# A change to a kernel

A Trainium2 kernel in raw Bass. Each change is traced through the code before it is run; then its result is given, and at the end why.

## The kernel

This version passes the check below. Parts that the changes do not touch are left out, as marked.

~~~python
from contextlib import ExitStack
import concourse.bass as bass
from concourse import mybir
F32 = mybir.dt.float32
F32R = mybir.dt.float32r
BF16 = mybir.dt.bfloat16
I32 = mybir.dt.int32
ALU = mybir.AluOpType
ACT = mybir.ActivationFunctionType
AX = mybir.AxisListType
P = 128
LN_EPS = 1e-5
# ... lines 13 to 18 left out
def adaln_ffn(nc, x_tok, x_tr, cond_w, ids_cond, ids_lora, gamma, beta, w1, b1, w3, b3, base_w, base_w_nat,
              lora_a, lora_bt, lora_b_nat, bias_row, bias_col, scaling, head_w, head_base, gate, branch_w, out):
    NB, _, NTOK, D = x_tok.shape
    KC = D // P
    PAIRS = KC // 2
    S = NTOK * P
# ... lines 25 to 36 left out
    HALF = NB // 2
# ... lines 38 to 44 left out
    def wait(eng, sem, n):
        if isinstance(n, int) and n <= 0:
            return
        eng.wait_ge(sem, n)
    with ExitStack() as ctx:
# ... lines 50 to 62 left out
        def sem(name):
            return ctx.enter_context(nc.semaphore(name))
        PS = ctx.enter_context(nc.psum_tensor("PS", [P, 8, H2], F32))
        T_BANK, O_BANK, LL_BANK, LG_BANK = 4, 6, 6, 7
# ... lines 67 to 69 left out
        xT_hi = sb("xT_hi", [P, KC, S], F32R)
        xT_lo = sb("xT_lo", [P, KC, S], F32R)
# ... lines 72 to 79 left out
        gate_c = sb("gate_c", [P, 4], F32)
# ... lines 81 to 87 left out
        vecs = sa("vecs", [P, 6, D], F32)
# ... lines 89 to 130 left out
        my = [sb(f"my{i}", [P, D], F32)[:, :] for i in range(MIX)]
        mr = [sb(f"mr{i}", [P, D], F32) for i in range(MIX)]
        dg = [sb(f"dg{i}", [P, NR, P], F32) for i in range(2)]
        rest.close()
        part_w.close()
# ... lines 136 to 142 stand in the diff
        st_max, st_inv, st_q, st_T, st_ev = sem("st_max"), sem("st_inv"), sem("st_q"), sem("st_T"), sem("st_ev")
        swst, swld = sem("swst"), sem("swld")
        v_mm, v_sb, v_T, v_hi, v_lo = sem("v_mm"), sem("v_sb"), sem("v_T"), sem("v_hi"), sem("v_lo")
        c_mm, c_sb, c_st = sem("c_mm"), sem("c_sb"), sem("c_st")
        wld = [sem(f"wld{i}") for i in range(PAIRS)]
        whi_done, wlo_done, l0_pair, l0_evac = sem("whi_done"), sem("wlo_done"), sem("l0_pair"), sem("l0_evac")
        ln_step, ln_sqrt, q1_done, q2_done = sem("ln_step"), sem("ln_sqrt"), sem("q1_done"), sem("q2_done")
        t1_done, e1_done, m1_done, o1_done = sem("t1_done"), sem("e1_done"), sem("m1_done"), sem("o1_done")
        t3_done, e3_done, m3_done, o3_done = sem("t3_done"), sem("e3_done"), sem("m3_done"), sem("o3_done")
        g_pre, g_act, g_step = sem("g_pre"), sem("g_act"), sem("g_step")
        xr_ld, xb3_done, x1_done = sem("xr_ld"), sem("xb3_done"), sem("x1_done")
        x1_st = [sem(f"x1_st{t}") for t in range(NTOK)]
        x1n_ld = [sem(f"x1n_ld{t}") for t in range(NTOK)]
        xt_done, xh_done, xl_done = sem("xt_done"), sem("xh_done"), sem("xl_done")
        a_ld, a_hi, a_lo, e_ld, e_hi, e_lo = sem("a_ld"), sem("a_hi"), sem("a_lo"), sem("e_ld"), sem("e_hi"), sem("e_lo")
        ll_done, f_done, ls_done = sem("ll_done"), sem("f_done"), sem("ls_done")
        l1_done, lg_done, y_ev, ss_done = sem("l1_done"), sem("lg_done"), sem("y_ev"), sem("ss_done")
        hd_step, hd_sqrt, hd_exp, xp_step = sem("hd_step"), sem("hd_sqrt"), sem("hd_exp"), sem("xp_step")
        xpT_done, xph_done, xpl_done, br_done = sem("xpT_done"), sem("xph_done"), sem("xpl_done"), sem("br_done")
        xrb_ld, rr_done = sem("xrb_ld"), sem("rr_done")
        y_st = [sem(f"y_st{t}") for t in range(NTOK)]
        r_st = [sem(f"r_st{t}") for t in range(NTOK)]
        sk_step, sk_exp = sem("sk_step"), sem("sk_exp")
        k_step = [sem(f"k_step{i}") for i in range(2)]
        my_ld = [sem(f"my_ld{i}") for i in range(MIX)]
        o_st = [sem(f"o_st{i}") for i in range(MIX)]
        dg_done, pm_done, pm_ev, mx_acc = sem("dg_done"), sem("pm_done"), sem("pm_ev"), sem("mx_acc")
        n_ld = [sem(f"n_ld{i}") for i in range(GROUP)]
        n_st = sem("n_st")
        b_zero = sem("b_zero")
        gate_step, gate_exp = sem("gate_step"), sem("gate_exp")
# ... lines 174 to 184 left out
        def _(sp):
            sp.dma_start(ids[0:1, 0, :], ids_cond).then_inc(ids_ld, 16)
            sp.dma_start(ids[0:1, 1, :], ids_lora).then_inc(ids_ld, 16)
            def load_w(s, pr):
                a = sp.value_load(ids[0:1, 0, bass.ds(s, 1)], min_val=0, max_val=cond_w.shape[0] - 1)
                if s == HALF:
                    sp.wait_ge(wlo_done, pr + 1)
                else:
                    wait(sp, l0_pair, (s - 1) * PAIRS + pr + 1)
                src = cond_w[bass.ds(a, 1), :, 2 * pr:2 * pr + 2, :].rearrange("a p c n -> (a p) c n")
                sp.dma_start(w_raw[pr][:, :, :], src).then_inc(wld[pr], 16)
                xs = x_tr[s:s + 1, :, 2 * pr:2 * pr + 2, :].rearrange("a p c n -> (a p) c n")
                sp.dma_start(x_raw[pr][:, :, :], xs).then_inc(wld[pr], 16)
            def load_base(pr):
                sp.wait_ge(l0_pair, (HALF - 1) * PAIRS + pr + 1)
                sp.dma_start(w_raw[pr][:, :, :], base_w[:, 2 * pr:2 * pr + 2, :]).then_inc(wld[pr], 16)
# ... lines 201 to 213 left out
            def load_xres(s):
                wait(sp, x1_done, NTOK * s)
                sp.dma_start(xres[:, :, :], x_tok[bass.ds(s, 1), :, :, :].rearrange("a p t n -> (a p) t n")).then_inc(xr_ld, 16)
            def store_x1(s, t):
                sp.wait_ge(x1_done, NTOK * s + t + 1)
                sp.dma_start(x1_dram[bass.ds(NTOK * s + t, 1), :, :].rearrange("a p n -> (a p) n"),
                             x1buf[t][:, :]).then_inc(x1_st[t], 16)
            load_stage(0)
            load_stage(1)
            sp.wait_ge(ids_ld, 32)
# ... lines 224 to 250 left out
            load_w(2, 2)
# ... lines 252 to 254 left out
            load_w(2, 3)
            load_nat(6)
            load_nat(7)
            def step_a(s):
                load_w(s + 1, 0)
                load_w(s + 1, 1)
                store_x1(s - 2, 0)
                load_w(s + 1, 2)
                store_x1(s - 2, 1)
                load_w(s + 1, 3)
                load_xres(s - 1)
# ... lines 266 to 279 stand in the diff
                    step_a_base(s)
                else:
                    step_a(s)
            sp.wait_ge(c_sb, 2)
# ... lines 284 to 292 stand in the diff
                sp.dma_start(x1n[t][:, :], x1_dram[bass.ds(NTOK * b + t, 1), :, :].rearrange("a p n -> (a p) n")
                             ).then_inc(x1n_ld[t], 16)
            def load_lora(b):
                a = sp.value_load(ids[0:1, 1, bass.ds(b, 1)], min_val=0, max_val=NA - 1)
                wait(sp, a_lo, b)
                sp.dma_start(a_st[:, :, :], lora_a[bass.ds(a, 1), :, :, :].rearrange("a p c r -> (a p) c r")).then_inc(a_ld, 16)
                wait(sp, e_lo, b)
                for r in (0, 32, 64):
                    sp.dma_start(estage[r:r + RANK, 0:D], lora_bt[bass.ds(a, 1), :, :].rearrange("a r n -> (a r) n")).then_inc(e_ld, 16)
                    sp.dma_start(estage[r:r + RANK, D:D + NH], c_dram[bass.ds(a, 1), :, :].rearrange("a r n -> (a r) n")).then_inc(e_ld, 16)
                    sp.dma_start(e_scale[r:r + RANK, :], scaling[bass.ds(a, 1), :].to_broadcast([RANK, 1])).then_inc(e_ld, 16)
            def load_xr(b):
                for t in range(NTOK):
                    wait(sp, r_st[t], 16 * b)
# ... lines 307 to 318 left out
            def step_b(b, first=False, last=False):
                if not first:
                    store_y(b - 1)
                if not last:
                    for t in range(NTOK):
                        load_x1n(b + 1, t)
                    load_lora(b + 1)
# ... lines 326 to 332 stand in the diff
            store_x1(NB - 2, 1)
            load_xres(NB - 1)
            for t in range(NTOK):
                load_x1n(1, t)
            sp.wait_ge(b_set, 1)
            for r in (RANK, 32 + RANK, 64 + RANK):
                sp.dma_start(estage[r:r + 1, 0:D], bias_row).then_inc(b_ld, 16)
                sp.dma_start(estage[r:r + 1, D:D + NH], cb_dram).then_inc(b_ld, 16)
            sp.dma_start(wbst[:, :, :], branch_w).then_inc(b_ld, 16)
            load_lora(0)
            store_x1(NB - 1, 0)
            store_x1(NB - 1, 1)
# ... lines 345 to 359 left out
            sp.wait_ge(wlo_done, PAIRS)
            for j in range(MIX):
                load_mix(j)
            sp.wait_ge(l1_done, 4 * NB)
# ... lines 364 to 390 left out
        def _(pool):
            nc.gpsimd.memset(ident[:, :], 0.0).then_inc(id_zero, 1)
            pool.wait_ge(id_zero, 1)
            nc.gpsimd.affine_select(out=ident[:, :], in_=ident[:, :], compare_op=ALU.not_equal, fill=1.0,
                                    base=0, pattern=[[-1, P]], channel_multiplier=1).then_inc(id_set, 1)
            def split_lo(pr):
                pool.wait_ge(whi_done, pr + 1)
                nc.gpsimd.tensor_tensor(w_lo[pr][:, :, :], w_raw[pr][:, :, :], w_hi[pr][:, :, :],
                                        ALU.subtract).then_inc(wlo_done, 1)
            def add_b3(s):
# ... lines 401 to 407 stand in the diff
            split_lo(1)
            add_b3(HALF - 2)
            split_lo(2)
            split_lo(3)
            for s in range(HALF - 1, NB):
                add_b3(s)
            def lora_lo(b):
                pool.wait_ge(a_hi, b + 1)
                nc.gpsimd.tensor_tensor(av_lo[:, :, 0:RANK], a_st[:, :, :], av_hi[:, :, 0:RANK],
                                        ALU.subtract).then_inc(a_lo, 1)
# ... lines 418 to 420 left out
        def _(act):
            def split_hi(pr):
                act.wait_ge(wld[pr], 32 * HALF + 16)
                nc.scalar.activation(w_hi[pr][:, :, :], w_raw[pr][:, :, :], ACT.Copy).then_inc(whi_done, 1)
# ... lines 425 to 431 left out
            def evac_l0(s, t):
                act.wait_ge(l0_pair, PAIRS * (s + 1))
                wait(act, t1_done, 4 * (s - 1) + 2 * t + 2)
                nc.scalar.activation(hbuf[t][:, :].rearrange("p (b n) -> p b n", b=2), PS[:, 2 * t:2 * t + 2, :],
                                     ACT.Copy).then_inc(l0_evac, 1)
# ... lines 437 to 440 left out
            def quant1(s, t):
                act.wait_ge(ln_step, LN_OPS * (NTOK * s + t + 1))
                nc.scalar.activation(hbuf[t][:, :], hbuf[t][:, :], ACT.Identity, bias=round_c[:, 0:1],
                                     scale=lnst[:, t, 9:10]).then_inc(q1_done, 1)
# ... lines 445 to 451 left out
            def evac_T(s, t, which):
                done, ev = (t1_done, e1_done) if which == 1 else (t3_done, e3_done)
                if which == 1:
                    wait(act, m3_done, 4 * (s - 1) + 2 * t + 2)
                else:
                    act.wait_ge(m1_done, 4 * s + 2 * t + 2)
                for h in range(2):
                    act.wait_ge(done, 4 * s + 2 * t + h + 1)
                    nc.scalar.activation(qT[t][:, 4 * h:4 * h + 4, :],
                                         PS[:, T_BANK + h, :].rearrange("p (c n) -> p c n", c=4),
                                         ACT.Identity, bias=round_c[:, 1:2]).then_inc(ev, 1)
            act.wait_ge(ones_set, 1)
            for m in range(KC):
                evac_stage(m)
                if m == 3:
                    for v, src in ((V_GAMMA, gamma), (V_BETA, beta)):
# ... lines 468 to 479 stand in the diff
            quant1(0, 0)
            evac_stage(KC + 2)
            evac_stage(KC + 3)
            ln_root(0, 1)
            evac_T(0, 0, 1)
            quant1(0, 1)
            evac_stage(KC + 4)
            evac_stage(KC + 5)
            evac_T(0, 1, 1)
            gelu(0, 0)
            quant2(0, 0)
            gelu(0, 1)
            quant2(0, 1)
            evac_l0(1, 0)
# ... lines 494 to 499 stand in the diff
            def composites_1():
                act.wait_ge(v_mm, KC)
                nc.scalar.activation(vsb[0:NH, :].rearrange("p (b n) -> p b n", b=2), PS[0:NH, O_BANK:O_BANK + 2, :],
                                     ACT.Copy).then_inc(v_sb, 1)
            def composites_2():
                act.wait_ge(c_mm, 2)
                nc.scalar.activation(csb[:, 0, :], PS[:, O_BANK, 0:NH], ACT.Copy).then_inc(c_sb, 1)
                nc.scalar.activation(csb[0:1, 1, :], PS[0:1, O_BANK, NH:2 * NH], ACT.Copy).then_inc(c_sb, 1)
                act.wait_ge(v_T, 1)
# ... lines 509 to 527 stand in the diff
                evac_T(s - 1, 1, 1)
                gelu(s - 1, 0)
                quant2(s - 1, 0)
                if s == HALF - 1:
# ... lines 532 to 549 stand in the diff
                nc.scalar.activation(av_hi[:, :, 0:RANK], a_st[:, :, :], ACT.Copy).then_inc(a_hi, 1)
            def stack_hi(b):
                act.wait_ge(e_ld, 16 * 9 * (b + 1))
                wait(act, l1_done, 4 * b)
                wait(act, lg_done, b)
                nc.scalar.activation(es[0:LZ, :], estage[:, :], ACT.Copy, scale=e_scale[:, 0:1]).then_inc(e_hi, 1)
            def evac_ll(b):
                act.wait_ge(ll_done, b + 1)
                nc.scalar.activation(fbuf[:, :], PS[:, LL_BANK, 0:S], ACT.Copy)
                nc.scalar.activation(ls[0:RANK, :], PS[0:RANK, LL_BANK, 0:S], ACT.Copy)
                nc.scalar.activation(ls[32:32 + RANK, :], PS[0:RANK, LL_BANK, 0:S], ACT.Copy).then_inc(f_done, 1)
            def evac_y(b, t):
                for h in range(2):
                    act.wait_ge(l1_done, 4 * b + 2 * t + h + 1)
                    wait(act, y_st[t], 16 * b)
                    nc.scalar.activation(y[t][:, h * H2:(h + 1) * H2], PS[:, 2 * t + h, :], ACT.Copy).then_inc(y_ev, 1)
# ... lines 566 to 571 left out
            def head_exp(b):
                act.wait_ge(hd_step, HD_OPS * b + 11)
                nc.scalar.activation(hp[:, :, :, :], sm[:, :, :, :], ACT.Exp).then_inc(hd_exp, 1)
            def evac_xp(b):
                act.wait_ge(xpT_done, b + 1)
# ... lines 577 to 588 stand in the diff
            evac_T(NB - 1, 1, 1)
            for t in range(NTOK):
                gelu(NB - 1, t)
                quant2(NB - 1, t)
            for t in range(NTOK):
                evac_T(NB - 1, t, 3)
            def step_b(b, first=False, last=False):
# ... lines 596 to 601 left out
                if not last:
                    lora_hi(b + 1)
                    evac_xT(b + 1, 0)
# ... lines 605 to 611 left out
            nc.scalar.activation(wb_hi[:, :, :], wbst[:, :, :], ACT.Copy).then_inc(wb_split, 1)
            lora_hi(0)
            def exponentials(g):
                act.wait_ge(sk_step, SK_OPS * g + 2)
                nc.scalar.activation(hres[g][:, :, :, :], skz[:, :, :, :], ACT.Exp, scale=INV_TAU).then_inc(sk_exp, 1)
# ... lines 617 to 619 left out
                nc.scalar.activation(hres[g][:, :, :, :], hres[g][:, :, :, :], ACT.Exp).then_inc(sk_exp, 1)
# ... lines 621 to 628 left out
            def diagonals(k):
                g, j = (0, k) if k < GROUP else (1, k - GROUP + BY_DVE)
                wait(act, pm_done, k - 1)
# ... lines 632 to 636 left out
            def evac_mix(k):
# ... lines 638 to 640 left out
                nc.scalar.activation(to[:, :].rearrange("p (b n) -> p b n", b=2), PS[:, b:b + 2, :], ACT.Copy).then_inc(pm_ev, 1)
# ... lines 642 to 656 left out
        def _(pe):
            pe.wait_ge(id_set, 1)
            def l0(s, pr):
                pe.wait_ge(wld[pr], 32 * s + 32 + (16 if s >= HALF else 0))
                if pr == 0:
                    wait(pe, l0_evac, NTOK * s)
                for c in range(2):
                    for t in range(NTOK):
                        for h in range(2):
                            mm = pe.matmul(PS[:, 2 * t + h, :], x_raw[pr][:, c, t * P:(t + 1) * P],
                                           w_raw[pr][:, c, h * H2:(h + 1) * H2],
                                           start=(pr == 0 and c == 0), stop=(pr == PAIRS - 1 and c == 1))
                mm.then_inc(l0_pair, 1)
            def stage_T(m):
                pe.wait_ge(st_q, m + 1)
                for h in range(2):
                    if m == KC + 4:
                        pe.wait_ge(e1_done, h + 1)
                    elif m == KC + 6:
                        pe.wait_ge(e1_done, 2 + h + 1)
                    else:
                        wait(pe, st_ev, 2 * (m - 1) + h + 1)
                    for c in range(4):
                        tr = pe.transpose(PS[:, T_BANK + h, c * P:(c + 1) * P],
                                          stage[m][:, (4 * h + c) * P:(4 * h + c + 1) * P], ident[:, :])
                    tr.then_inc(st_T, 1)
            def t_bank_free(s, t, which, h):
                if which == 1 and s == 0:
# ... lines 685 to 691 stand in the diff
                elif which == 1:
                    wait(pe, e3_done, 4 * (s - 1) + 2 + h + 1)
                else:
                    pe.wait_ge(e1_done, 4 * s + 2 + h + 1)
            def o_bank_free(s, t, which, h):
                if t == 1:
                    pe.wait_ge(o1_done if which == 1 else o3_done, 4 * s + h + 1)
                elif which == 1:
                    wait(pe, o3_done, 4 * (s - 1) + 2 + h + 1)
                else:
                    pe.wait_ge(o1_done, 4 * s + 2 + h + 1)
            def transposes(s, t, which):
                q, done, src = (q1_done, t1_done, hbuf) if which == 1 else (q2_done, t3_done, gbuf)
                pe.wait_ge(q, NTOK * s + t + 1)
                for h in range(2):
                    t_bank_free(s, t, which, h)
                    for c in range(4):
                        tr = pe.transpose(PS[:, T_BANK + h, c * P:(c + 1) * P],
                                          src[t][:, (4 * h + c) * P:(4 * h + c + 1) * P], ident[:, :])
                    tr.then_inc(done, 1)
            def product(s, t, which):
                ev, done, wq = (e1_done, m1_done, w1q) if which == 1 else (e3_done, m3_done, w3q)
                pe.wait_ge(ev, 4 * s + 2 * t + 2)
                for h in range(2):
                    o_bank_free(s, t, which, h)
                    for c in range(KC):
                        mm = pe.matmul(PS[:, O_BANK + h, :], qT[t][:, c, :], wq[:, c, h * H2:(h + 1) * H2],
                                       start=(c == 0), stop=(c == KC - 1))
                    mm.then_inc(done, 1)
# ... lines 721 to 740 left out
            def composites_1():
                pe.wait_ge(misc_ld, 5 * 16)
# ... lines 743 to 762 left out
            def step_a(s):
                transposes(s - 2, 0, 3)
                l0(s, 0)
                if s == 3:
                    composites_2()
                    l0(s, 1)
                    pe.wait_ge(c_sb, 2)
                    pe.wait_ge(v_lo, 1)
                product(s - 2, 0, 3)
                transposes(s - 2, 1, 3)
                if s != 3:
                    l0(s, 1)
                product(s - 2, 1, 3)
                transposes(s - 1, 0, 1)
                l0(s, 2)
# ... lines 778 to 793 stand in the diff
                        tr = pe.transpose(PS[:, T_BANK + h, c * P:(c + 1) * P],
                                          x1n[t][:, (4 * h + c) * P:(4 * h + c + 1) * P], ident[:, :])
                    tr.then_inc(xt_done, 1)
            def low_and_heads(b):
                pe.wait_ge(xl_done, 4 * b + 4)
                pe.wait_ge(a_lo, b + 1)
                if isinstance(b, int) and b == 0:
                    pe.wait_ge(o3_done, 4 * NB)
                elif not (isinstance(b, int) and b == 1):
                    pe.wait_ge(rr_done, b * NTOK - NTOK)
                for i, (a, xx) in enumerate(((av_hi, xT_hi), (av_lo, xT_hi), (av_hi, xT_lo))):
# ... lines 805 to 808 left out
            def base(b, t, h):
                if isinstance(b, int) and b == 0:
                    pe.wait_ge(l0_evac, NTOK * (NB - 1) + t + 1)
                else:
                    pe.wait_ge(y_ev, b * 4 + (2 * t + h - 3))
                pe.wait_ge(xl_done, 4 * b + 2 * t + 2)
                for c in range(KC):
                    for xx, ws in ((xT_hi, w_hi), (xT_hi, w_lo), (xT_lo, w_hi)):
                        pe.matmul(PS[:, 2 * t + h, :], xx[:, c, t * P:(t + 1) * P],
                                  ws[c // 2][:, c % 2, h * H2:(h + 1) * H2],
                                  start=(c == 0 and xx is xT_hi and ws is w_hi), stop=False)
            def low_rank(b, t, h):
                pe.wait_ge(ls_done, b + 1)
                pe.wait_ge(e_lo, b + 1)
                pe.matmul(PS[:, 2 * t + h, :], ls[:, t * P:(t + 1) * P], es[:, h * H2:(h + 1) * H2],
                          start=False, stop=True).then_inc(l1_done, 1)
            def heads(b):
                wait(pe, xpl_done, b)
# ... lines 827 to 848 left out
            def step_b(b, first=False, last=False):
                base(b, 0, 0)
# ... lines 851 to 853 left out
                base(b, 0, 1)
# ... lines 855 to 858 left out
                base(b, 1, 0)
                low_rank(b, 1, 0)
                heads(b)
                if not last:
                    x_transposes(b + 1, 0)
                base(b, 1, 1)
# ... lines 865 to 883 stand in the diff
                product(NB - 1, t, 3)
            low_and_heads(0)
            for t in range(NTOK):
                for h in range(2):
                    low_rank(0, t, h)
            heads(0)
            x_transposes(1, 0)
            x_transposes(1, 1)
# ... lines 892 to 921 left out
        def _(dve):
            nc.vector.memset(round_c[:, 0:1], ROUND)
            nc.vector.memset(round_c[:, 1:2], -ROUND).then_inc(ones_set, 1)
            nc.vector.memset(av_hi[:, :, :].bitcast(F32), 0.0)
            nc.vector.memset(av_lo[:, :, :].bitcast(F32), 0.0).then_inc(ones_set, 1)
            def quantise_stage(m):
                for u in (m, m + 1):
                    dve.wait_ge(st_ld[u], 16)
                    nc.vector.tensor_reduce(wsc[:, 0, u:u + 1], stage[u][:, :], AX.X, ALU.max,
                                            apply_absolute_value=True).then_inc(st_max, 1)
                for u in (m, m + 1):
                    dve.wait_ge(st_max, 2 * m + 1 + u - m)
                    nc.vector.tensor_scalar(wsc[:, 1, u:u + 1], wsc[:, 0, u:u + 1], 1.0 / QMAX, Q_FLOOR,
                                            ALU.mult, ALU.max).then_inc(st_max, 1)
                for u in (m, m + 1):
                    dve.wait_ge(st_max, 2 * m + 3 + u - m)
                    nc.vector.reciprocal(wsc[:, 2, u:u + 1], wsc[:, 1, u:u + 1]).then_inc(st_inv, 1)
                for u in (m, m + 1):
                    dve.wait_ge(st_inv, u + 1)
                    nc.vector.tensor_scalar(stage[u][:, :], stage[u][:, :], wsc[:, 2, u:u + 1], ROUND,
                                            ALU.mult, ALU.add).then_inc(st_q, 1)
            def layer_norm(s, t):
                k = LN_OPS * (NTOK * s + t)
                h = hbuf[t]
                dve.wait_ge(l0_evac, NTOK * s + t + 1)
                nc.vector.bn_stats(bnst[:, t, 0:6], h[:, 0:H2]).then_inc(ln_step, 1)
                nc.vector.bn_stats(bnst[:, t, 6:12], h[:, H2:D]).then_inc(ln_step, 1)
                dve.wait_ge(ln_step, k + 2)
                nc.vector.memset(lnst[:, t, 10:11], 0.0)
                nc.vector.bn_aggr(lnst[:, t, 0:2], bnst[:, t, :]).then_inc(ln_step, 1)
                dve.wait_ge(ln_step, k + 3)
                nc.vector.tensor_scalar(lnst[:, t, 2:3], lnst[:, t, 1:2], LN_EPS, None, ALU.add).then_inc(ln_step, 1)
                nc.vector.scalar_tensor_tensor(out=h[:, :], in0=h[:, :], scalar=lnst[:, t, 0:1], in1=vecs[:, V_GAMMA, :],
                                               op0=ALU.subtract, op1=ALU.mult).then_inc(ln_step, 1)
                dve.wait_ge(ln_sqrt, NTOK * s + t + 1)
                nc.vector.reciprocal(lnst[:, t, 4:5], lnst[:, t, 3:4]).then_inc(ln_step, 1)
                dve.wait_ge(ln_step, k + 6)
                nc.vector.tensor_scalar(lnst[:, t, 5:6], lnst[:, t, 4:5], lnst[:, t, 4:5], lnst[:, t, 2:3],
                                        ALU.mult, ALU.mult).then_inc(ln_step, 1)
                dve.wait_ge(ln_step, k + 7)
                nc.vector.tensor_scalar(lnst[:, t, 5:6], lnst[:, t, 5:6], -0.5, 1.5, ALU.mult, ALU.add).then_inc(ln_step, 1)
                dve.wait_ge(ln_step, k + 8)
                nc.vector.tensor_scalar(lnst[:, t, 6:7], lnst[:, t, 5:6], lnst[:, t, 4:5], None, ALU.mult).then_inc(ln_step, 1)
                dve.wait_ge(ln_step, k + 9)
                nc.vector.scalar_tensor_tensor(out=h[:, :], in0=h[:, :], scalar=lnst[:, t, 6:7], in1=vecs[:, V_BETA, :],
                                               op0=ALU.mult, op1=ALU.add).then_inc(ln_step, 1)
                dve.wait_ge(ln_step, k + 10)
                nc.vector.tensor_reduce(lnst[:, t, 7:8], h[:, :], AX.X, ALU.max, apply_absolute_value=True).then_inc(ln_step, 1)
                dve.wait_ge(ln_step, k + 11)
                nc.vector.tensor_scalar(lnst[:, t, 8:9], lnst[:, t, 7:8], 1.0 / QMAX, Q_FLOOR,
                                        ALU.mult, ALU.max).then_inc(ln_step, 1)
                dve.wait_ge(ln_step, k + 12)
                nc.vector.reciprocal(lnst[:, t, 9:10], lnst[:, t, 8:9]).then_inc(ln_step, 1)
            def finish_w1(s, t):
                j = NTOK * s + t
                g = gbuf[t]
                wait(dve, t3_done, 4 * (s - 1) + 2 * t + 2)
                for h in range(2):
                    dve.wait_ge(m1_done, 2 * j + h + 1)
                    nc.vector.scalar_tensor_tensor(out=g[:, h * H2:(h + 1) * H2], in0=PS[:, O_BANK + h, :],
                                                   scalar=lnst[:, t, 8:9], in1=vecs[:, V_SW1, h * H2:(h + 1) * H2],
                                                   op0=ALU.mult, op1=ALU.mult).then_inc(o1_done, 1)
                dve.wait_ge(o1_done, 2 * j + 2)
                nc.vector.tensor_tensor(g[:, :], g[:, :], vecs[:, V_B1, :], ALU.add).then_inc(g_pre, 1)
                dve.wait_ge(g_act, j + 1)
                nc.vector.tensor_reduce(q2st[:, t, 0:1], g[:, :], AX.X, ALU.max, apply_absolute_value=True).then_inc(g_step, 1)
                dve.wait_ge(g_step, G_OPS * j + 1)
                nc.vector.tensor_scalar(q2st[:, t, 1:2], q2st[:, t, 0:1], 1.0 / QMAX, Q_FLOOR,
                                        ALU.mult, ALU.max).then_inc(g_step, 1)
                dve.wait_ge(g_step, G_OPS * j + 2)
                nc.vector.reciprocal(q2st[:, t, 2:3], q2st[:, t, 1:2]).then_inc(g_step, 1)
            def finish_w3(s, t):
                j = NTOK * s + t
                wait(dve, x1_st[t], 16 * s)
                for h in range(2):
                    dve.wait_ge(m3_done, 2 * j + h + 1)
                    nc.vector.scalar_tensor_tensor(out=x1buf[t][:, h * H2:(h + 1) * H2], in0=PS[:, O_BANK + h, :],
                                                   scalar=q2st[:, t, 1:2], in1=vecs[:, V_SW3, h * H2:(h + 1) * H2],
                                                   op0=ALU.mult, op1=ALU.mult).then_inc(o3_done, 1)
                dve.wait_ge(o3_done, 2 * j + 2)
                dve.wait_ge(xb3_done, j + 1)
# ... lines 1003 to 1008 stand in the diff
            nc.vector.tensor_scalar(gate_c[:, 1:2], gate_c[:, 2:3], 1.0, None, ALU.add).then_inc(gate_step, 1)
            dve.wait_ge(gate_step, 2)
            nc.vector.reciprocal(gate_c[:, 2:3], gate_c[:, 1:2]).then_inc(gate_step, 1)
# ... lines 1012 to 1032 stand in the diff
                    dve.wait_ge(swld, 32)
                if s == 3:
                    composites()
                finish_w3(s - 2, 0)
# ... lines 1037 to 1051 stand in the diff
                                               in1=es[32:64, :], op0=ALU.mult, op1=ALU.subtract).then_inc(e_lo, 1)
                dve.wait_ge(f_done, b + 1)
                nc.vector.tensor_tensor(ls[LO:LO + RANK, :], PS[0:RANK, LL_BANK, 0:S], ls[0:RANK, :],
                                        ALU.subtract).then_inc(ls_done, 1)
            def softmaxes(b):
# ... lines 1057 to 1063 left out
                nc.vector.tensor_scalar(hd[:, 1, :], hd[:, 0, :], 1.0 / D, RMS_EPS, ALU.mult, ALU.add).then_inc(hd_step, 1)
                n[0] += 1
                dve.wait_ge(hd_sqrt, b + 1)
                link(nc.vector.reciprocal(hd[:, 3, :], hd[:, 2, :]))
                link(nc.vector.tensor_tensor(hd[:, 4, :], hd[:, 3, :], hd[:, 3, :], ALU.mult))
# ... lines 1069 to 1072 left out
                for t in range(NTOK):
                    nc.vector.scalar_tensor_tensor(out=hz[:, t, :], in0=PS[:, LG_BANK, t * NH:(t + 1) * NH],
                                                   scalar=hd[:, 5, t:t + 1], in1=hbase[:, :],
                                                   op0=ALU.mult, op1=ALU.add).then_inc(hd_step, 1)
# ... lines 1077 to 1082 left out
                nc.vector.tensor_tensor(sm[:, :, :, :], hl, smr[:, 0, :].rearrange("p (t k i) -> p t k i", t=NTOK, i=1)
                                        .to_broadcast([P, NTOK, 2, NS]), ALU.subtract).then_inc(hd_step, 1)
# ... lines 1085 to 1092 left out
            def gather(b):
                wait(dve, xpT_done, b)
                for t in range(NTOK):
                    nc.vector.tensor_scalar(xp[t][:, :], y[t][:, 0:C], hp[:, t, 0, 0:1], None, ALU.mult).then_inc(xp_step, 1)
                for r in range(1, NS):
                    for t in range(NTOK):
                        dve.wait_ge(xp_step, 8 * b + 2 * r + t - 1)
                        nc.vector.scalar_tensor_tensor(out=xp[t][:, :], in0=y[t][:, r * C:(r + 1) * C],
                                                       scalar=hp[:, t, 0, r:r + 1], in1=xp[t][:, :],
                                                       op0=ALU.mult, op1=ALU.add).then_inc(xp_step, 1)
            def lo_xp(b):
                dve.wait_ge(xph_done, b + 1)
                nc.vector.tensor_tensor(xpT_lo[:, :, :, :], PS[:, LG_BANK, :].rearrange("p (t c n) -> p t c n", t=NTOK, c=2),
                                        xpT_hi[:, :, :, :], ALU.subtract).then_inc(xpl_done, 1)
            def distribute(b):
                dve.wait_ge(xrb_ld, 16 * NTOK * (b + 1))
                dve.wait_ge(br_done, b + 1)
                for t in range(NTOK):
                    for r in range(NS):
                        ins = nc.vector.scalar_tensor_tensor(out=xr[t][:, r * C:(r + 1) * C], in0=PS[:, LL_BANK, t * C:(t + 1) * C],
                                                             scalar=hp[:, t, 1, r:r + 1], in1=xr[t][:, r * C:(r + 1) * C],
                                                             op0=ALU.mult, op1=ALU.add)
# ... lines 1115 to 1124 stand in the diff
            dve.wait_ge(m1_done, 4 * NB)
            nc.vector.memset(estage[:, :], 0.0)
            nc.vector.memset(e_scale[:, :], 1.0)
            nc.vector.memset(es[:, :].bitcast(F32), 0.0)
# ... lines 1129 to 1135 left out
            nc.vector.tensor_tensor(wb_lo[:, :, :], wbst[:, :, :], wb_hi[:, :, :], ALU.subtract).then_inc(wb_split, 1)
            def rows(v, n):
                return v.rearrange("p t (i o) -> p t i o", o=1).to_broadcast([P, n, NS, NS])
            def cols(v, n):
                return v.rearrange("p t (o j) -> p t o j", o=1).to_broadcast([P, n, NS, NS])
# ... lines 1141 to 1144 left out
            def sinkhorn_start(g):
# ... lines 1146 to 1160 left out
                for i in range(2):
                    nc.vector.tensor_tensor(kmat[i][:, :, :, :], hr[:, chain[i], :, :], cols(ska[:, 1, chain[i], :], HG),
                                            ALU.mult).then_inc(k_step[i], 1)
# ... lines 1164 to 1253 left out
    I = {k: np.asarray(v) for k, v in inputs.items()}
# ... lines 1255 to 1298 left out
~~~

## The check

Each version is built for the chip and then run in the instruction-level simulator with its race detector on. The run must end, and the outputs must be finite and agree with the reference within bounds. A version can fail by a data race, a semaphore race, a deadlock, NaN or inf, wrong values, a read of memory that it has not written, or a refusal by the build. The simulator fills memory that was never written with NaN and refuses most reads of bytes that still belong to an earlier tile.

## Change 1, to the kernel above

~~~diff
--- before.py
+++ after.py
@@ -136,7 +136,7 @@
         ny = [sb_in(ctx, f"ny{i}", [P, D], F32) for i in range(GROUP)]
         nr = [sb_in(ctx, f"nr{i}", [P, D], F32) for i in range(GROUP)]
         hflat = [h[:, :, :, :].rearrange("p t i j -> p (t i j)") for h in hres]
-        vec_ld, ids_ld, ones_set = sem("vec_ld"), sem("ids_ld"), sem("ones_set")
+        vec_ld, bias_ld, ids_ld, ones_set = sem("vec_ld"), sem("bias_ld"), sem("ids_ld"), sem("ones_set")
         id_zero, id_set = sem("id_zero"), sem("id_set")
         misc_ld, wb_split, b_set, b_ld = sem("misc_ld"), sem("wb_split"), sem("b_set"), sem("b_ld")
         st_ld = [sem(f"st_ld{i}") for i in range(ST)]
@@ -266,14 +266,14 @@
             def step_a_base(s):
                 load_base(0)
                 store_x1(s - 2, 0)
+                load_base(1)
                 load_w(s + 1, 0)
-                load_base(1)
                 store_x1(s - 2, 1)
-                load_w(s + 1, 1)
                 load_base(2)
                 load_xres(s - 1)
+                load_w(s + 1, 1)
+                load_base(3)
                 load_w(s + 1, 2)
-                load_base(3)
                 load_w(s + 1, 3)
             for s in range(2, NB - 1):
                 if s + 1 == HALF:
@@ -284,9 +284,6 @@
             sp.dma_start(c_dram.rearrange("a r n -> (a r) n"), csb[:, 0, :]).then_inc(c_st, 16)
             sp.dma_start(cb_dram, csb[0:1, 1, :]).then_inc(c_st, 16)
             sp.wait_ge(c_st, 32)
-            store_x1(NB - 3, 0)
-            store_x1(NB - 3, 1)
-            load_xres(NB - 2)
             def load_x1n(b, t):
                 sp.wait_ge(x1_st[t], b * 16 + 16)
                 wait(sp, xt_done, b * 4 + (2 * t - 2))
@@ -326,7 +323,10 @@
                 if not first:
                     store_r(b - 1)
                 load_xr(b)
-            sp.wait_ge(l0_pair, PAIRS * NB)
+            store_x1(NB - 3, 0)
+            store_x1(NB - 3, 1)
+            load_xres(NB - 2)
+            sp.wait_ge(l0_pair, PAIRS * NB - 1)
             for t in range(NTOK):
                 load_x1n(0, t)
             store_x1(NB - 2, 0)
@@ -401,7 +401,7 @@
                 pool.wait_ge(xr_ld, 16 * (s + 1))
                 for t in range(NTOK):
                     nc.gpsimd.tensor_tensor(xres[:, t, :], xres[:, t, :], vecs[:, V_B3, :], ALU.add).then_inc(xb3_done, 1)
-            pool.wait_ge(vec_ld, 16 * 4)
+            pool.wait_ge(bias_ld, 16 * 2)
             for s in range(HALF - 2):
                 add_b3(s)
             split_lo(0)
@@ -468,12 +468,10 @@
                         act.dma_start(vecs[:, v, :], src.to_broadcast([P, D])).then_inc(vec_ld, 16)
                     act.dma_start(hbase[:, :], head_base.to_broadcast([P, NH])).then_inc(misc_ld, 16)
                     act.dma_start(gate_c[:, 0:1], gate.to_broadcast([P, 1])).then_inc(misc_ld, 16)
-            act.wait_ge(gate_step, 1)
-            nc.scalar.activation(gate_c[:, 2:3], gate_c[:, 1:2], ACT.Exp).then_inc(gate_exp, 1)
             evac_l0(0, 0)
             evac_l0(0, 1)
             for v, src in ((V_B1, b1), (V_B3, b3)):
-                act.dma_start(vecs[:, v, :], src.to_broadcast([P, D])).then_inc(vec_ld, 16)
+                act.dma_start(vecs[:, v, :], src.to_broadcast([P, D])).then_inc(bias_ld, 16)
             ln_root(0, 0)
             evac_stage(KC)
             evac_stage(KC + 1)
@@ -494,6 +492,8 @@
             evac_l0(1, 1)
             evac_stage(KC + 6)
             evac_stage(KC + 7)
+            act.wait_ge(gate_step, 1)
+            nc.scalar.activation(gate_c[:, 2:3], gate_c[:, 1:2], ACT.Exp).then_inc(gate_exp, 1)
             act.dma_start(w24[:, :, :], head_w).then_inc(misc_ld, 16)
             act.dma_start(bcol[:, :], bias_col).then_inc(misc_ld, 16)
             act.dma_start(bnat[:, :], lora_b_nat).then_inc(misc_ld, 16)
@@ -509,19 +509,27 @@
                 act.wait_ge(ones_set, 2)
                 nc.scalar.activation(av_hi[:, :, VC:VC + NH], PS[:, O_BANK + 1, 0:KC * NH].rearrange("p (c n) -> p c n", c=KC),
                                      ACT.Copy).then_inc(v_hi, 1)
+            def evac_xT(b, t):
+                for h in range(2):
+                    act.wait_ge(xt_done, 4 * b + 2 * t + h + 1)
+                    wait(act, l1_done, 4 * (b - 1) + 2 * t + 2)
+                    nc.scalar.activation(xT_hi[:, 4 * h:4 * h + 4, t * P:(t + 1) * P],
+                                         PS[:, T_BANK + h, :].rearrange("p (c n) -> p c n", c=4), ACT.Copy).then_inc(xh_done, 1)
             def step_a(s):
                 if s == 3:
                     composites_1()
                 ln_root(s - 1, 0)
                 evac_T(s - 2, 0, 3)
+                if s == HALF:
+                    split_hi(2)
                 quant1(s - 1, 0)
                 if s == 3:
                     composites_2()
-                if s == HALF:
-                    split_hi(3)
                 ln_root(s - 1, 1)
                 evac_T(s - 2, 1, 3)
                 quant1(s - 1, 1)
+                if s == HALF:
+                    split_hi(3)
                 evac_T(s - 1, 0, 1)
                 if s == HALF - 1:
                     split_hi(0)
@@ -532,18 +540,13 @@
                     split_hi(1)
                 evac_l0(s, 0)
                 evac_l0(s, 1)
+                if s == NB - 1:
+                    evac_xT(0, 0)
+                    evac_xT(0, 1)
                 gelu(s - 1, 1)
                 quant2(s - 1, 1)
-                if s == HALF - 1:
-                    split_hi(2)
             for s in range(2, NB):
                 step_a(s)
-            def evac_xT(b, t):
-                for h in range(2):
-                    act.wait_ge(xt_done, 4 * b + 2 * t + h + 1)
-                    wait(act, l1_done, 4 * (b - 1) + 2 * t + 2)
-                    nc.scalar.activation(xT_hi[:, 4 * h:4 * h + 4, t * P:(t + 1) * P],
-                                         PS[:, T_BANK + h, :].rearrange("p (c n) -> p c n", c=4), ACT.Copy).then_inc(xh_done, 1)
             def lora_hi(b):
                 act.wait_ge(a_ld, 16 * (b + 1))
                 wait(act, ll_done, b)
@@ -577,12 +580,10 @@
                 wait(act, br_done, b)
                 nc.scalar.activation(xpT_hi[:, :, :, :], PS[:, LG_BANK, :].rearrange("p (t c n) -> p t c n", t=NTOK, c=2),
                                      ACT.Copy).then_inc(xph_done, 1)
+            evac_T(NB - 2, 0, 3)
             ln_root(NB - 1, 0)
-            evac_T(NB - 2, 0, 3)
+            quant1(NB - 1, 0)
             evac_T(NB - 2, 1, 3)
-            quant1(NB - 1, 0)
-            evac_xT(0, 0)
-            evac_xT(0, 1)
             evac_T(NB - 1, 0, 1)
             ln_root(NB - 1, 1)
             quant1(NB - 1, 1)
@@ -685,7 +686,7 @@
                     pe.wait_ge(st_ev, 2 * (KC + 3 + 2 * t) + h + 1)
                 elif which == 3 and s == 0 and t == 0:
                     pe.wait_ge(st_ev, 2 * (KC + 7) + h + 1)
-                elif which == 1 and s == NB - 1 and t == 0:
+                elif which == 3 and s == NB - 2 and t == 0:
                     pe.wait_ge(xl_done, 2 + h + 1)
                 elif t == 1:
                     pe.wait_ge(e1_done if which == 1 else e3_done, 4 * s + h + 1)
@@ -778,16 +779,19 @@
                 product(s - 1, 0, 1)
                 transposes(s - 1, 1, 1)
                 l0(s, 3)
+                if s == NB - 1:
+                    x_transposes(0, 0)
+                    x_transposes(0, 1)
                 product(s - 1, 1, 1)
                 if s == 2:
                     composites_1()
-            for s in range(2, NB):
-                step_a(s)
             def x_transposes(b, t):
                 pe.wait_ge(x1n_ld[t], 16 * (b + 1))
                 for h in range(2):
-                    if t == 0 and isinstance(b, int) and b < 2:
-                        pe.wait_ge(e3_done, 4 * (NB - 2 + b) + 2 + h + 1)
+                    if t == 0 and isinstance(b, int) and b == 0:
+                        pe.wait_ge(e1_done, 4 * (NB - 2) + 2 + h + 1)
+                    elif t == 0 and isinstance(b, int) and b == 1:
+                        pe.wait_ge(e3_done, 4 * (NB - 1) + 2 + h + 1)
                     else:
                         pe.wait_ge(xl_done, b * 4 + (2 * t + h - 1))
                     for c in range(4):
@@ -865,19 +869,20 @@
                 low_rank(b, 1, 1)
                 if not last:
                     x_transposes(b + 1, 1)
-            for t in range(NTOK):
-                transposes(NB - 2, t, 3)
-                product(NB - 2, t, 3)
-            x_transposes(0, 0)
-            x_transposes(0, 1)
+            for s in range(2, NB):
+                step_a(s)
             pe.wait_ge(wlo_done, PAIRS)
             base(0, 0, 0)
+            transposes(NB - 2, 0, 3)
+            product(NB - 2, 0, 3)
+            base(0, 0, 1)
+            transposes(NB - 2, 1, 3)
+            product(NB - 2, 1, 3)
             transposes(NB - 1, 0, 1)
             product(NB - 1, 0, 1)
-            base(0, 0, 1)
+            base(0, 1, 0)
             transposes(NB - 1, 1, 1)
             product(NB - 1, 1, 1)
-            base(0, 1, 0)
             base(0, 1, 1)
             for t in range(NTOK):
                 transposes(NB - 1, t, 3)
@@ -1003,6 +1008,17 @@
                 nc.vector.tensor_tensor(x1buf[t][:, :], x1buf[t][:, :], xres[:, t, :], ALU.add).then_inc(x1_done, 1)
             for m in range(0, KC, 2):
                 quantise_stage(m)
+            quantise_stage(KC)
+            quantise_stage(KC + 2)
+            dve.wait_ge(vec_ld, 16 * 2)
+            layer_norm(0, 0)
+            quantise_stage(KC + 4)
+            layer_norm(0, 1)
+            quantise_stage(KC + 6)
+            dve.wait_ge(bias_ld, 16 * 2)
+            dve.wait_ge(swld, 16)
+            finish_w1(0, 0)
+            finish_w1(0, 1)
             dve.wait_ge(misc_ld, 2 * 16)
             nc.vector.tensor_scalar(gate_c[:, 1:2], gate_c[:, 0:1], -1.0, None, ALU.mult).then_inc(gate_step, 1)
             dve.wait_ge(gate_exp, 1)
@@ -1012,21 +1028,16 @@
             dve.wait_ge(gate_step, 3)
             nc.vector.tensor_scalar(gate_c[:, 3:4], gate_c[:, 2:3], -1.0, 1.0, ALU.mult, ALU.add).then_inc(gate_step, 1)
             dve.wait_ge(gate_step, 4)
-            quantise_stage(KC)
-            quantise_stage(KC + 2)
-            dve.wait_ge(vec_ld, 16 * 2)
-            layer_norm(0, 0)
-            quantise_stage(KC + 4)
-            layer_norm(0, 1)
-            quantise_stage(KC + 6)
-            dve.wait_ge(vec_ld, 16 * 4)
-            dve.wait_ge(swld, 16)
-            finish_w1(0, 0)
-            finish_w1(0, 1)
             def composites():
                 dve.wait_ge(v_hi, 1)
                 nc.vector.tensor_tensor(av_lo[:, :, VC:VC + NH], PS[:, O_BANK + 1, 0:KC * NH].rearrange("p (c n) -> p c n", c=KC),
                                         av_hi[:, :, VC:VC + NH], ALU.subtract).then_inc(v_lo, 1)
+            def lo_xT(b, t):
+                for h in range(2):
+                    dve.wait_ge(xh_done, 4 * b + 2 * t + h + 1)
+                    nc.vector.tensor_tensor(xT_lo[:, 4 * h:4 * h + 4, t * P:(t + 1) * P],
+                                            PS[:, T_BANK + h, :].rearrange("p (c n) -> p c n", c=4),
+                                            xT_hi[:, 4 * h:4 * h + 4, t * P:(t + 1) * P], ALU.subtract).then_inc(xl_done, 1)
             def step_a(s):
                 layer_norm(s - 1, 0)
                 if s == 2:
@@ -1037,15 +1048,12 @@
                 layer_norm(s - 1, 1)
                 finish_w3(s - 2, 1)
                 finish_w1(s - 1, 0)
+                if s == NB - 1:
+                    lo_xT(0, 0)
+                    lo_xT(0, 1)
                 finish_w1(s - 1, 1)
             for s in range(2, NB):
                 step_a(s)
-            def lo_xT(b, t):
-                for h in range(2):
-                    dve.wait_ge(xh_done, 4 * b + 2 * t + h + 1)
-                    nc.vector.tensor_tensor(xT_lo[:, 4 * h:4 * h + 4, t * P:(t + 1) * P],
-                                            PS[:, T_BANK + h, :].rearrange("p (c n) -> p c n", c=4),
-                                            xT_hi[:, 4 * h:4 * h + 4, t * P:(t + 1) * P], ALU.subtract).then_inc(xl_done, 1)
             def lo_stacks(b):
                 dve.wait_ge(e_hi, b + 1)
                 nc.vector.scalar_tensor_tensor(out=es[32:64, :], in0=estage[32:64, :], scalar=e_scale[32:64, 0:1],
@@ -1115,10 +1123,8 @@
                     ins.then_inc(rr_done, 1)
             layer_norm(NB - 1, 0)
             finish_w3(NB - 2, 0)
-            lo_xT(0, 0)
+            layer_norm(NB - 1, 1)
             finish_w3(NB - 2, 1)
-            lo_xT(0, 1)
-            layer_norm(NB - 1, 1)
             finish_w1(NB - 1, 0)
             finish_w1(NB - 1, 1)
             dve.wait_ge(l0_pair, PAIRS * NB)
~~~

### Trace

1. Inventory, in diff order.
- `bias_ld` is a new semaphore.
- SP `step_a_base`: base and sample loads are reordered over `w_raw`, `x_raw`, `wld`.
- SP: `store_x1(NB-3, *)` and `load_xres(NB-2)` move below some function definitions; the wait before `load_x1n(0, t)` drops to `PAIRS * NB - 1`.
- Pool and ACT: b1 and b3 loads count on `bias_ld`. The gate Exp moves behind `evac_stage(KC + 7)`.
- ACT: `split_hi(2)` and `split_hi(3)` move within step HALF; `evac_xT(0, *)` moves into step NB-1; the tail is reordered.
- PE: `t_bank_free` clause, `x_transposes` position and waits, `base` interleaving.
- DVE: gate chain after `finish_w1(0, 1)`; `lo_xT(0, *)` moves into step NB-1; the tail is reordered.
The printed indices give PAIRS=4, KC=8, NTOK=2. NB is not printed; NB=8, HALF=4 is used, with HALF=3 checked where it matters.

2. `bias_ld`. Gamma and beta give `vec_ld` 32; DVE waits `vec_ld, 16 * 2`, now the full total. b1 and b3 give `bias_ld` 32; Pool waits 32 before reading V_B3, and DVE waits 32 before `finish_w1` reads V_B1. The Trainium skill's DMA page warns that two DMAs in flight on one semaphore reveal completion only at the full count; both waits are at the full count. Both printed `vec_ld, 16 * 4` waits are replaced.

3. Gate. Could `misc_ld` 32 on DVE now be met by w24, bcol or bnat? ACT issues those after `act.wait_ge(gate_step, 1)`, and the first `gate_step` increment follows DVE's `misc_ld, 2 * 16`. Only hbase and gate can supply the 32. Cycle? ACT reaches the Exp after gelu(0,0), gelu(0,1), evac_l0(1,*) and evac_stage(14, 15). DVE reaches its gate block after all four late quantise calls and `finish_w1(0, 1)`, which need only those gelus. PE's stage_T(14) needs e1_done, produced earlier. ACT's Exp then needs one DVE instruction that waits on nothing later. No cycle; PE `composites_1` (misc_ld 80) comes in step 2, after those loads.

4. SP `step_a_base(3)`: base0, store(1,0), base1, w(4,0), store(1,1), base2, xres(2), w(4,1), base3, w(4,2), w(4,3).
- w(4,0) waits wlo 1: `split_lo(0)` follows `split_hi(0)` in ACT step 3, needing base0 (l0_pair 13). Pool is past add_b3(0,1), with xres(1) loaded in SP step 2.
- w(4,1) waits wlo 2: `split_hi(1)` needs base1, issued before.
- xres(2) waits x1_done 4, from DVE step 3, and comes before w(4,2), which is needed because Pool runs `add_b3(2)` before `split_lo(2)`.
- w(4,2) waits wlo 3: `split_hi(2)` in ACT step 4 after `evac_T(2,0,3)`, needing PE's transposes(2,0,3), which precede every l0(4,·).
- w(4,3) waits wlo 4: `split_hi(3)` after quant1(3,1). That needs evac_T(2,1,3), so PE must get through l0(4,0), product(2,0,3), transposes(2,1,3). Only w(4,0) is needed, already issued. DVE's layer_norm(3,1) sits behind finish_w3(2,0), which needs xb3_done 5 from add_b3(2): Pool has done it.
PE then meets l0(4,1), l0(4,2), l0(4,3) with their loads obtainable.
With HALF=3, add_b3(1) is supplied by xres(1) before the blocking w loads, so the same chain drains.

5. Overwrites of `w_raw`/`x_raw`: base waits l0_pair; each w(HALF, pr) waits wlo pr+1, which implies split_hi read and split_lo read are complete. wld counts: 128, then 144 for split_hi, then 176 for l0(4); each next increment is issued after the previous consumer. Clean.

6. Moved SP stores: only `def` bodies lie between the old and new places, so instruction order is unchanged. The lowered wait is different: with l0_pair 31, l0(7,3) may still be reading `x_raw[3]` and `w_raw[3]` while x1n is being filled. Does x1n share bytes with pair 3? The allocation of x1n is left out. What shows is that pairs 0 to 2 are finished at 31. Nothing printed places x1n over pair 3, so no failure follows from it. Later fills into estage and wbst still sit behind `b_set`, and DVE waits for `l0_pair, PAIRS * NB` before its memsets.

7. PE step 7: ..., transposes(6,1,1), l0(7,3), x_transposes(0,0), x_transposes(0,1), product(6,1,1).
- x_transposes(0,0) waits x1n_ld and e1_done 27, 28: evac_T(6,1,1), the last readers of banks 4 and 5. SP gets to load_x1n after stores of sample 5 and xres(6), x1_done 12; DVE finish_w3(5,*) precedes lo_xT, and its product(5,1,3) is earlier on PE.
- x_transposes(0,1) waits xl_done 1, 2. DVE reaches lo_xT(0,0) after finish_w1(6,0), needing product(6,0,1) (earlier on PE) and gelu(6,0) (ACT before evac_xT). ACT evac_xT follows evac_l0(7,1), needing l0_pair 32, posted before x_transposes.
- product(6,1,1) needs e1_done 28 and o1_done 25, 26, both available.
No cycle. evac_xT(0, ·)'s l1_done thresholds are -2 and 0, skipped.

8. PE tail. Is T_BANK protected at transposes(6,0,3)? The new clause waits xl_done 3+h, which is lo_xT(0,1) half h, after ACT's xh_done read. transposes(7,0,1) now falls to e3_done 4*6+3+h = 27+h, evac_T(6,1,3), the right last reader. x_transposes(1,0) waits e3_done 31, 32, equal to the old formula.
The accumulation groups of base(0,t,h) open in banks 0 to 3, one per bank, while products use 6, 7 and transposes 4, 5; the PSUM page's first_mm clears only its own bank. base waits l0_evac 15 or 16 and xl_done 2 or 4, covering every xT read.

9. Tail cycles. ACT: evac_T(6,0,3), ln_root(7,0), quant1(7,0), evac_T(6,1,3), evac_T(7,0,1), ln_root(7,1), quant1(7,1), evac_T(7,1,1). DVE: LN(7,0), w3(6,0), LN(7,1), w3(6,1), w1(7,0), w1(7,1).
product(6,1,3) needs o3_done 25, 26 from w3(6,0): after LN(7,0), whose root ACT supplies. product(7,0,1) needs o3_done 27, 28 from w3(6,1), behind LN(7,1), whose root follows evac_T(7,0,1). That evacuation needs transposes(7,0,1), which PE issues before the product. product(7,1,1) needs o1_done 29, 30 from the first part of w1(7,0), before its g_act wait; gelu(7,0) waits for transposes(7,1,1), not for product(7,1,1). Closed.

10. Names and early writes: evac_xT, lo_xT and x_transposes are all defined before the step loops that call them. xT_hi is written after l0_pair 32 in both versions; xT_lo follows xh_done. qT reuse: evac_T(7,0,1) waits m3_done 26. x1buf reuse: finish_w3(6,t) waits x1_st[t] 96, from six stores.

11. Weighing: every printed chain drains and every moved bank access has its wait. The riskiest new access is the x1n load under `PAIRS * NB - 1`, whose overlap is unprinted; on the bank side it is transposes(6,0,3), closed by `pe.wait_ge(xl_done, 2 + h + 1)`. The forecast is a pass, with a race through x1n's placement as the residual risk.

Verdict before the run: it passes the check (chance of passing: 80 in 100).

### Result

The version passed the check. It also gave the right result on a Trainium2 chip.

## Why change 1 passed

A near version failed with a semaphore race:

~~~text
SemaphoreRace: Activation (I-1108) increments semaphore 100:vec_ld from 32 to 48 and is not ordered after DVE (I-4631)'s wait for it >= 32, which can be met by Activation (I-1084) (incremented it to 16), Activation (I-1085) (incremented it to 32) and also by Activation (I-1085) (incremented it to 32) and this update: on hardware the wait may pass after either.
~~~

From that version to this one:

~~~diff
--- before.py
+++ after.py
@@ -137,5 +137,5 @@
         nr = [sb_in(ctx, f"nr{i}", [P, D], F32) for i in range(GROUP)]
         hflat = [h[:, :, :, :].rearrange("p t i j -> p (t i j)") for h in hres]
-        vec_ld, ids_ld, ones_set = sem("vec_ld"), sem("ids_ld"), sem("ones_set")
+        vec_ld, bias_ld, ids_ld, ones_set = sem("vec_ld"), sem("bias_ld"), sem("ids_ld"), sem("ones_set")
         id_zero, id_set = sem("id_zero"), sem("id_set")
         misc_ld, wb_split, b_set, b_ld = sem("misc_ld"), sem("wb_split"), sem("b_set"), sem("b_ld")
@@ -402,5 +402,5 @@
                 for t in range(NTOK):
                     nc.gpsimd.tensor_tensor(xres[:, t, :], xres[:, t, :], vecs[:, V_B3, :], ALU.add).then_inc(xb3_done, 1)
-            pool.wait_ge(vec_ld, 16 * 4)
+            pool.wait_ge(bias_ld, 16 * 2)
             for s in range(HALF - 2):
                 add_b3(s)
@@ -472,5 +472,5 @@
             evac_l0(0, 1)
             for v, src in ((V_B1, b1), (V_B3, b3)):
-                act.dma_start(vecs[:, v, :], src.to_broadcast([P, D])).then_inc(vec_ld, 16)
+                act.dma_start(vecs[:, v, :], src.to_broadcast([P, D])).then_inc(bias_ld, 16)
             ln_root(0, 0)
             evac_stage(KC)
@@ -1016,5 +1016,5 @@
             layer_norm(0, 1)
             quantise_stage(KC + 6)
-            dve.wait_ge(vec_ld, 16 * 4)
+            dve.wait_ge(bias_ld, 16 * 2)
             dve.wait_ge(swld, 16)
             finish_w1(0, 0)
~~~

The place most easily broken is DVE's `dve.wait_ge(vec_ld, 16 * 2)` before `layer_norm(0, 0)`, which reads V_GAMMA and later V_BETA. In the near version b1 and b3 also counted on `vec_ld`. Its message says the increment from 32 to 48 by Activation (I-1108) is not ordered after DVE (I-4631)'s wait for >= 32. By the code I-1108 is likely the b1 load, and I-1084 and I-1085 the gamma and beta loads.

The rule comes from the message: a later increment that could help meet a wait must be ordered after that wait or after the increments that the wait counted. The Trainium skill's DMA page gives the chip reason: with DMAs sharing a semaphore, partial completions of a later one can fill an earlier one's count.

`.then_inc(bias_ld, 16)` closes it. `vec_ld` now ends at 32 and `bias_ld` at 32, and Pool and DVE wait for these totals.

The kernel before the change also shared `vec_ld`. There DVE's gate block, with `dve.wait_ge(misc_ld, 2 * 16)` and `gate_exp`, stood before the wait, and ACT issued b1 and b3 only after `act.wait_ge(gate_step, 1)`; the checker likely took this as ordering them after gamma and beta. Moving the gate block removed that. This link is not shown by any run.

The trace in hindsight. The forecast was right. Step 2 decided it: both waits stand at the full count of 32, and it cites the hazard of two DMAs on one semaphore. It did not ask why sharing `vec_ld` had passed before, nor tie the split to the moved gate block. Step 1 misplaced one line: `split_hi(2)` does not move within step HALF but from the end of step HALF-1 into step HALF, as step 4 then has it. The recounted values agree (`l0_pair` 31, `e1_done` 27 and 28, `xl_done` 3 and 4, `o3_done` 27 and 28).

NB=8 was assumed. Step 6 rested on the left-out placement of x1n, and step 9's claim about what gelu(7,0) waits for on gelu's left-out body. The pass settles the x1n doubt for the checker; the correct chip run agrees but does not prove the placement.

To carry over. When a change moves a block of waits on one engine, check each partial-count wait on a semaphore that later DMAs also increment: either the total is final or those DMAs are ordered after the wait or after the increments that it counts.
